# A change to a kernel

A Trainium2 kernel in raw Bass. Each change is traced through the code before it is run; then its result is given, and at the end why.

## The inputs

From the reference program:

~~~python
kernel_name = 'mk_prb_d4_jaxref_r8_e15e8f'
~~~

The reference program's inputs, by name, type and shape:

~~~text
L0_attn_x: float32 [4, 1024, 128]
L0_attn_ln_w: float32 [128]
L0_attn_ln_b: float32 [128]
L0_attn_f_inW: float32 [512, 128]
L0_attn_f_convW: float32 [256, 1, 4]
L0_attn_f_convb: float32 [256]
L0_attn_f_xprojW: float32 [40, 256]
L0_attn_f_dtW: float32 [256, 8]
L0_attn_f_dtb: float32 [256]
L0_attn_f_A_log: float32 [256, 16]
L0_attn_f_Dskip: float32 [256]
L0_attn_f_outW: float32 [128, 256]
L0_attn_b_inW: float32 [512, 128]
L0_attn_b_convW: float32 [256, 1, 4]
L0_attn_b_convb: float32 [256]
L0_attn_b_xprojW: float32 [40, 256]
L0_attn_b_dtW: float32 [256, 8]
L0_attn_b_dtb: float32 [256]
L0_attn_b_A_log: float32 [256, 16]
L0_attn_b_Dskip: float32 [256]
L0_attn_b_outW: float32 [128, 256]
L0_attn_proj_W: float32 [128, 256]
L0_attn_proj_b: float32 [128]
L0_ffn_gate_w: float32 [8, 128]
L0_ffn_gate_b: float32 [8]
L0_ffn_expert_w: float32 [8, 128, 128]
L0_ffn_expert_b: float32 [8, 128]
L1_attn_w_q: float32 [128]
L1_attn_w_k: float32 [128]
L1_attn_w_v: float32 [128]
L1_attn_w_o: float32 [128]
L1_ffn_w1: float32 [8, 512, 128]
L1_ffn_b1: float32 [8, 512]
L1_ffn_w2: float32 [8, 128, 512]
L1_ffn_b2: float32 [8, 128]
L2_attn_W_in: float32 [812, 128]
L2_attn_W_out: float32 [128, 256]
L2_attn_dt_bias: float32 [4]
L2_attn_B_bias: float32 [4, 128]
L2_attn_C_bias: float32 [4, 128]
L2_attn_B_norm_w: float32 [128]
L2_attn_C_norm_w: float32 [128]
L2_attn_D_param: float32 [4]
L2_ffn_weight: float32 [128, 128]
L2_ffn_alpha: float32 [1]
L2_ffn_bias: float32 [128]
L3_attn_W_qkv: float32 [128, 384]
L3_attn_b_qkv: float32 [384]
L3_attn_W_out: float32 [128, 128]
L3_attn_b_out: float32 [128]
L3_ffn_router_w: float32 [8, 128]
L3_ffn_w1: float32 [8, 512, 128]
L3_ffn_b1: float32 [8, 512]
L3_ffn_w2: float32 [8, 128, 512]
L3_ffn_b2: float32 [8, 128]
~~~

## The kernel

This version passes the check below. Parts that the changes do not touch are left out, as marked.

~~~python
import itertools
from contextlib import ExitStack
import numpy as np
import concourse.bass as bass
from concourse import mybir
from concourse.alu_op_type import AluOpType as ALU
ACT = mybir.ActivationFunctionType
F32 = mybir.dt.float32
BF16 = mybir.dt.bfloat16
AX_X = mybir.AxisListType.X
ds = bass.ds
P = 128
B, S, D = 4, 1024, 128
TOK = B * S
NT = TOK // P
CH = 512
# ... lines 17 to 21 left out
        self.sem = k.sem(name)
# ... lines 23 to 32 left out
        self.sem, self.base = k.step_sems[engine], k.step_base[engine]
# ... lines 34 to 58 left out
    def done(self, ins, name):
        self.emitted.append(name)
        assert self.order[:len(self.emitted)] == self.emitted, (name, self.order[len(self.emitted) - 1])
        ins.then_inc(self.sem, 1)
    def close(self):
        assert self.emitted == self.order, self.order[len(self.emitted):]
class Kit:
# ... lines 66 to 72 left out
    def sem(self, name):
        return self.ctx.enter_context(self.nc.semaphore(name))
    def sb(self, name, shape, dt=F32, ctx=None):
        return (ctx or self.ctx).enter_context(self.nc.sbuf_tensor(name, shape, dt))
def when(eng, steps, name, *rounds):
    eng.wait_ge(steps.sem, steps.at(name, *rounds))
def hold(k, eng):
    eng.sem_inc(k.held, 1)
class Stream:
    def __init__(self, k, name, names, lead=2):
        self.names, self.lead = names, lead
        self.sem, self.next = k.sem(name), 0
    def seed(self, eng):
        eng.sem_inc(self.sem, self.lead * len(self.names))
    def at(self, name, n):
        return n * len(self.names) + (self.lead * len(self.names) + self.names.index(name) + 1)
    def done(self, ins, name):
        assert self.names[self.next] == name, (self.names[self.next], name)
        self.next = (self.next + 1) % len(self.names)
        ins.then_inc(self.sem, 1)
# ... lines 93 to 131 left out
def norm_stage(k, tag, src, keep=None, loads=None):
    nc = k.nc
    with ExitStack() as ctx:
        stats = k.sb(f"{tag}_stats", [P, NT, 6], ctx=ctx)
        tmp = k.sb(f"{tag}_tmp", [P, 6, NT], ctx=ctx)
        xn = k.sb(f"{tag}_xn", [P, 2, 4, D], ctx=ctx)
# ... lines 138 to 212 left out
ITEMS = [(d, b) for d in range(2) for b in range(B)]
# ... lines 214 to 218 left out
        self.sem, self.names, self.count = k.sem(name), names, 0
    def at(self, name, i):
        return i * len(self.names) + self.names.index(name) + 1
    def done(self, ins, name, i):
        self.count += 1
        assert self.count == self.at(name, i), (name, i)
        ins.then_inc(self.sem, 1)
def mamba_weights(k, ctx, E):
    ins = k.ins
    sb = lambda x, shape, dt=F32: k.sb("m_" + x, shape, dt, ctx=ctx)
    W = {"inz": sb("inw_z", [P, 2, DI]), "wk": E["wk"],
# ... lines 230 to 241 left out
        E[name] = flat3(W["hC"][:, 1])[:, at:at + size]
# ... lines 243 to 263 left out
def front_stage(k, pad, W, loads, E, gating, rest):
    nc, ins = k.nc, k.ins
    with ExitStack() as ctx:
# ... lines 267 to 286 left out
        with nc.Block() as block:
# ... lines 288 to 303 left out
            def _(dve):
# ... lines 305 to 332 left out
                def normalize(n):
# ... lines 334 to 336 left out
                    scale = both if kind == "a" else rstd
# ... lines 338 to 375 left out
            def _(act):
# ... lines 377 to 382 left out
                def evacuate(n):
# ... lines 384 to 386 left out
                    if kind == "a":
                        b, t = divmod(g * CH, S)
                        t = act.activation(pad[:, b * ROW + PAD + t:b * ROW + PAD + t + CH], bank, ACT.Identity,
                                           scale=ln[:, 0:1], bias=ln[:, 1:2])
# ... lines 391 to 422 left out
def mamba_stage(k, pad, W, E):
    nc, ins = k.nc, k.ins
    with ExitStack() as ctx:
# ... lines 426 to 476 left out
        with nc.Block() as block:
# ... lines 478 to 610 left out
            def _(act):
# ... lines 612 to 614 left out
                def inputs(i, c):
                    d = ITEMS[i][0]
                    for t in range(NT_S):
# ... lines 618 to 621 left out
                        A_PREP.done(act.activation(u[:, i % 2, c, t * CH:t * CH + CH], ps[:, bankP + 1 - t, :], ACT.Silu,
                                                   bias=col[:, d, 0, c:c + 1]), f"u{c}{t}", i)
# ... lines 624 to 630 left out
                def step_parts(i, c):
                    d = ITEMS[i][0]
                    for t in range(NT_S):
# ... lines 634 to 640 left out
                        A_PREP.done(act.activation(delta[:, i % 2, c, cols], ps[:, bankP + 1 - t, :], ACT.Relu,
                                                   bias=col[:, d, 1, c:c + 1]), f"relu{c}{t}", i)
                        A_PREP.done(act.activation(soft[:, c, cols], ps[:, bankP + 1 - t, :], ACT.Abs,
                                                   bias=col[:, d, 1, c:c + 1]), f"abs{c}{t}", i)
# ... lines 645 to 657 left out
                def decay(n):
                    i, x, s = parts(n)
                    for c in range(HALF):
# ... lines 661 to 665 left out
                        act.activation(ps[:, bankA + m % 3, :], delta[:, i % 2, c, chunk(i, x)], ACT.Exp,
                                       scale=An[:, ITEMS[i][0], c, s:s + 1]).then_inc(decayed, 1)
# ... lines 668 to 849 left out
def moe0_weights(k, ctx):
    ins = k.ins
    sb = lambda x, shape, dt=F32: k.sb("e0_" + x, shape, dt, ctx=ctx)
    E = {"wk": sb("conv_w", [P, 2, CONV, DI]), "eb": sb("expert_b", [P, NE]), "projb": sb("proj_b", [P, 1]),
# ... lines 854 to 859 left out
def moe0_stage(k, E, loads):
    nc = k.nc
    with ExitStack() as ctx:
        sb = lambda x, shape, dt=F32: k.sb("e0_" + x, shape, dt, ctx=ctx)
        scale, col = sb("scale", [P, NE]), sb("bias", [P, NE])
# ... lines 865 to 885 left out
        with nc.Block() as block:
# ... lines 887 to 960 left out
                step(dve.tensor_scalar(scale[:], k.ps[:, 6, 0:NE], 1.0 / (2 * TOK), None, ALU.mult), "scale")
# ... lines 962 to 979 left out
            def _(act):
                def relu(i, e):
# ... lines 982 to 985 left out
                    A.done(act.activation(r[:, n % 4, :], k.ps[:, n % 4, :], ACT.Relu, scale=scale[:, e:e + 1],
                                          bias=col[:, e:e + 1]), f"relu{i}{e}")
# ... lines 988 to 1016 left out
HEADS, HD = 16, D // 16
# ... lines 1018 to 1043 left out
def layer1_weights(k, ctx):
    ins = k.ins
    sb = lambda x, shape, dt=F32: k.sb("l1_" + x, shape, dt, ctx=ctx)
    W = {"w": sb("w", [P, 4]), "head": sb("head", [P, P]), "w1": sb("w1", [P, NE, DFF]),
# ... lines 1048 to 1061 left out
def layer1_stage(k, W, loads):
    nc = k.nc
    with ExitStack() as ctx:
# ... lines 1065 to 1093 left out
        done = lambda q: [f"sign%d%d" % completed(q)] if completed(q) else []
# ... lines 1095 to 1103 left out
        with nc.Block() as block:
            block.sync(loads)
            @block.vector
            def _(dve):
# ... lines 1108 to 1133 left out
                def bias(e):
# ... lines 1135 to 1256 left out
            def _(act):
                def gelu(e, f):
# ... lines 1259 to 1261 left out
                    A.done(act.activation(h[:, e % NHID, f, :], k.ps[:, bank_h + f % 2, :], ACT.Gelu,
                                          bias=W["b1"][:, e, f:f + 1]), f"gelu{e}{f}")
# ... lines 1264 to 1282 left out
                for e in early:
                    for b in range(B):
                        w = act.activation(rows[:, e, b, :], k.x_tm[:, b * NE + e, :], ACT.Identity, scale=rstd[:, e, b:b + 1],
                                           bias=shift[:, e, b:b + 1])
# ... lines 1287 to 1305 left out
H2, HP = 4, 64
# ... lines 1307 to 1316 left out
def mamba3_gates_stage(k, L):
    nc = k.nc
    with ExitStack() as ctx:
# ... lines 1320 to 1327 left out
        wt, nw, keep = L["ternary"], L["norm_w"], L["keep"]
# ... lines 1329 to 1353 left out
        with nc.Block() as block:
# ... lines 1355 to 1418 left out
            def _(act):
# ... lines 1420 to 1424 left out
                def deviation(u):
                    when(act, V, f"ss{u}")
                    A.done(act.activation(ssq[:, u * 8:u * 8 + 8], ssq[:, u * 8:u * 8 + 8], ACT.Sqrt, scale=1.0 / P,
                                          bias=k.eps), f"std{u}")
# ... lines 1429 to 1464 left out
            def _(dve):
# ... lines 1466 to 1511 left out
                step(dve.tensor_tensor(L["wdiag"][:], dt, lam[:], ALU.mult), "wdiag")
# ... lines 1513 to 1519 left out
                step(dve.tensor_tensor(w1[:], L["v"][:], L["wdiag"][:], ALU.add), "w1")
# ... lines 1521 to 1563 left out
def mamba3_chunks_stage(k, L):
    nc = k.nc
    with ExitStack() as ctx:
        sb = lambda x, shape, dt=F32: k.sb("c2_" + x, shape, dt, ctx=ctx)
        xs, xns = sb("x", [P, 2, DI2]), sb("xn", [P, 2, P])
        ta = sb("triu_adt", [P, H2, P])
        bch = sb("bch", [P, 2, 2, H2, P])
        pa, pb, pc, pd = (sb(f"rope{i}", [P, 2, H2, NANG]) for i in range(4))
        wt = sb("wt", [P, 2, H2, P])
        bw = sb("bw", [P, 2, H2, P])
        bF, cF, cFe = sb("bF", [P, H2, P]), sb("cF", [P, H2, P]), sb("cFe", [P, 2, H2, P])
        ebc, arg, E = sb("ebc", [P, 2, H2, P]), sb("arg", [P, H2, P]), sb("E", [P, 2, H2, P])
        M = sb("M", [P, 2, H2, P])
        H, Ht = sb("H", [P, H2, HP]), sb("Ht", [P, H2, HP])
        g = sb("g", [P, 2, 2, P])
        RV, SV = Stream(k, "rope_dve", ["bch", "ab", "n1", "arg"]), Stream(k, "score_dve", ["cFe", "Q", "M"])
        RA, SA = Stream(k, "rope_act", ["ta", "ebc", "E", "wt"]), Stream(k, "score_act", ["xn", "bF", "cF", "x"])
        RG, SG = Stream(k, "rope_pool", ["cd", "n2"]), Stream(k, "score_pool", ["bw"])
        RT, ST = Stream(k, "rope_pe", ["cum"]), Stream(k, "score_pe", ["x", "trB", "trC", "st"])
        BT = Stream(k, "b_pe", ["y", "state", "out"])
        BV = Stream(k, "b_dve", ["g", "H", "x"])
        BG = Stream(k, "b_pool", ["Ht"])
        zero = k.sem("s_H_zero")
# ... lines 1587 to 1597 left out
        with nc.Block() as block:
            @block.vector
            def _(dve):
                for stream in (RV, SV, BV):
                    stream.seed(dve)
                dve.memset(H[:], 0.0).then_inc(zero, 1)
                def accept(c):
                    when(dve, BT, "out", c)
                    x = k.x_tm[:, ds(c, 1), :].rearrange("p a n -> p (a n)")
                    BV.done(dve.tensor_tensor(x, x, k.ps[:, outb, 0:D], ALU.add), "x")
                def rotate(c, u, done):
                    when(dve, ST, "trC", c - 2)
                    when(dve, SG, "bw", c - 2)
                    src = L["bc"][:, ds(c, 1), :].rearrange("p a (r n) -> p (a r) n", r=2)
# ... lines 1612 to 1615 left out
                    cos = L["cos"][:, ds(c, 1), :].rearrange("p a (h n) -> p a h n", h=H2).to_broadcast([P, 2, H2, NANG])
                    sin = L["sin"][:, ds(c, 1), :].rearrange("p a (h n) -> p a h n", h=H2).to_broadcast([P, 2, H2, NANG])
# ... lines 1618 to 1624 left out
                def argument(c, u):
                    when(dve, RA, "ebc", c)
                    when(dve, RT, "cum", c)
                    for hd in range(H2):
                        a = dve.scalar_tensor_tensor(out=arg[:, hd, :], in0=k.ps[:, cum, hd * P:hd * P + P],
                                                     scalar=L["cum"][:, ds(c, 1), hd], in1=L["maskneg"][:],
                                                     op0=ALU.subtract, op1=ALU.add)
                    RV.done(a, "arg")
                def step(r, s, b, u):
# ... lines 1634 to 1639 left out
                    if s is not None:
                        when(dve, SA, "cF", s)
                        when(dve, RA, "ebc", s)
                        when(dve, BT, "y", s - 2)
                        SV.done(dve.tensor_tensor(cFe[:, 1 - u], cF[:], ebc[:, 1 - u], ALU.mult), "cFe")
                    if b is not None:
                        when(dve, BT, "y", b)
                        y = k.ps[:, yb, 0:2 * P].rearrange("p (a n) -> p a n", a=2)
                        BV.done(dve.tensor_tensor(g[:, u], y, L["zs"][:, :, ds(b * P, P)], ALU.mult), "g")
# ... lines 1649 to 1651 left out
                                                  ALU.add), "H")
                    if s is not None:
                        when(dve, ST, "st", s)
                        when(dve, RA, "E", s)
                        SV.done(dve.tensor_tensor(flat(M[:, 1 - u]), k.ps[:, st, :], flat(E[:, 1 - u]), ALU.mult), "Q")
                        when(dve, SV, "Q", s)
                        when(dve, RA, "wt", s)
                        SV.done(dve.tensor_tensor(M[:, 1 - u], M[:, 1 - u], wt[:, 1 - u], ALU.mult), "M")
                pipeline(step, dve)
                accept(NT - 1)
            @block.gpsimd
            def _(pool):
                for stream in (RG, SG, BG):
                    stream.seed(pool)
                full = [P, H2, P]
                def step(r, s, b, u):
                    wide = lambda x, c: x[:, ds(c, 1), :].rearrange("p a h -> p (a h)").unsqueeze(2).to_broadcast(full)
                    if b is not None:
                        when(pool, BV, "H", b - 1)
                        hold(k, pool)
                        ce = L["cend"][:, ds(b, 1), :].rearrange("p a h -> p (a h)").unsqueeze(2).to_broadcast([P, H2, HP])
                        BG.done(pool.tensor_tensor(Ht[:], H[:], ce, ALU.mult), "Ht")
                    if r is not None:
# ... lines 1675 to 1678 left out
                        cos = L["cos"][:, ds(r, 1), :].rearrange("p a (h n) -> p a h n", h=H2).to_broadcast([P, 2, H2, NANG])
                        sin = L["sin"][:, ds(r, 1), :].rearrange("p a (h n) -> p a h n", h=H2).to_broadcast([P, 2, H2, NANG])
# ... lines 1681 to 1694 left out
            def _(act):
                for stream in (RA, SA):
                    stream.seed(act)
                def step(r, s, b, u):
                    if r is not None:
                        when(act, RT, "cum", r - 1)
                        for hd in range(H2):
                            t = act.activation(ta[:, hd, :], k.triu[:], ACT.Copy, scale=L["adt"][:, ds(r, 1), hd])
                        RA.done(t, "ta")
                    if s is not None:
                        when(act, BT, "out", s - 2)
                        SA.done(act.copy(xns[:, 1 - u, :], k.xnT[:, ds(s * P, P)]), "xn")
                    if r is not None:
                        when(act, RT, "cum", r)
                        when(act, SV, "cFe", r - 2)
                        RA.done(act.activation(flat(ebc[:, u]), k.ps[:, cum, :], ACT.Exp), "ebc")
                    if s is not None:
                        when(act, ST, "trB", s)
                        when(act, ST, "st", s - 1)
                        SA.done(act.copy(flat(bF[:]), k.ps[:, trB, :]), "bF")
                        when(act, ST, "trC", s)
                        when(act, SV, "cFe", s - 1)
                        SA.done(act.copy(flat(cF[:]), k.ps[:, trC, :]), "cF")
                        SA.done(act.copy(xs[:, 1 - u, :], k.ps[:, xb, 0:DI2]), "x")
                    if r is not None:
                        when(act, RV, "arg", r)
                        when(act, SV, "Q", r - 2)
                        RA.done(act.activation(E[:, u], arg[:], ACT.Exp), "E")
                        when(act, SV, "M", r - 2)
                        for hd in range(H2):
                            t = act.activation(wt[:, u, hd, :], L["strict"][:], ACT.Identity, scale=L["v"][:, ds(r, 1), hd],
                                               bias=L["wdiag"][:, ds(r, 1), hd])
                        RA.done(t, "wt")
                pipeline(step, act)
            @block.tensor
            def _(pe):
                for stream in (RT, ST, BT):
                    stream.seed(pe)
                def step(r, s, b, u):
                    if r is not None:
                        when(pe, RA, "ta", r)
                        when(pe, RV, "arg", r - 1)
                        RT.done(pe.matmul(k.ps[:, cum, :], k.ones[:], flat(ta[:]), start=True, stop=True), "cum")
                    if s is not None:
                        when(pe, SA, "xn", s)
# ... lines 1740 to 1743 left out
                        for q, (bank, name) in enumerate(((trB, "trB"), (trC, "trC"))):
                            for hd in range(H2):
                                t = pe.transpose(k.ps[:, bank, hd * P:hd * P + P], bch[:, 1 - u, q, hd, :], k.ident[:])
                            ST.done(t, name)
                    if b is not None:
                        when(pe, SV, "M", b)
                        when(pe, SA, "x", b)
                        when(pe, BV, "H", b - 1)
                        for hd in range(H2):
                            o = k.ps[HP * (hd % 2):HP * (hd % 2) + HP, yb, (hd // 2) * P:(hd // 2) * P + P]
                            x = xs[:, u, hd * HP:hd * HP + HP]
                            if hd % 2 == 0:
                                pe.matmul(k.ps[:, yb, hd // 2 * P:hd // 2 * P + P], flat(L["winD"][:, hd:hd + 2, :]),
                                          xns[:, u, :], start=True, stop=False, skip_group_check=True)
                            pe.matmul(o, x, M[:, u, hd, :], start=False, stop=False, skip_group_check=True)
                            t = pe.matmul(o, H[:, hd, :], cFe[:, u, hd, :], start=False, stop=True, skip_group_check=True)
                        BT.done(t, "y")
                        when(pe, SG, "bw", b)
                        for hd in range(H2):
                            t = pe.matmul(k.ps[:, stateb, hd * HP:hd * HP + HP], bw[:, u, hd, :],
                                          xs[:, u, hd * HP:hd * HP + HP], start=True, stop=True)
                        BT.done(t, "state")
                    if s is not None:
                        when(pe, SA, "cF", s)
                        when(pe, SV, "Q", s - 1)
                        for hd in range(H2):
                            t = pe.matmul(k.ps[:, st, hd * P:hd * P + P], bF[:, hd, :], cF[:, hd, :], start=True, stop=True)
                        ST.done(t, "st")
                    if b is not None:
                        o = k.ps[:, outb, 0:D]
                        when(pe, BV, "x", b - 1)
                        pe.matmul(o, k.ones[0:1, :], L["bias"][:], start=True, stop=False)
# ... lines 1776 to 1782 left out
def layer2_weights(k, ctx):
    ins, s_w = k.ins, k.sem("s_g2_weights")
    sb = lambda x, shape, dt=F32: k.sb("l2_" + x, shape, dt, ctx=ctx)
    L = {"winT": sb("winT", [P, SM0 + NSM]), "woutT": sb("woutT", [P, 2, D]), "hbias": sb("hbias", [P, 2, H2, P]),
         "bias": sb("bias", [1, D]), "maskneg": sb("maskneg", [P, P]), "strict": sb("strict", [P, P]),
# ... lines 1788 to 1790 left out
    def weights(sp):
        loads = [(L["winT"][:], ins["L2a_winT"]), (L["ternary"][:], ins["L2f_weightT"]),
                 (L["woutT"][:], ins["L2a_woutT"].rearrange("(c p) n -> p c n", p=P)),
                 (L["shift"][:], ins["shift"]), (L["corner"][:], ins["corner"]),
                 (L["maskneg"][:], ins["maskneg"]), (L["strict"][:], ins["strict"]),
# ... lines 1796 to 1801 left out
                 (L["bias"][:], ins["L2f_bias"].rearrange("(a n) -> a n", a=1))]
# ... lines 1803 to 1806 left out
def layer2(k, L):
    with ExitStack() as ctx:
        sb = lambda x, shape, dt=F32: k.sb("l2_" + x, shape, dt, ctx=ctx)
        L.update({x: sb(x, [P, NT, H2]) for x in ("adt", "cum", "wdiag", "v", "wb", "cend")})
        L.update(weff=sb("weff", [P, D]), winD=sb("winD", [P, H2, HP]), zs=sb("zs", [P, 2, TOK]), bc=sb("bc", [P, NT, 2 * P]),
                 sin=sb("sin", [P, NT, H2 * NANG]), cos=sb("cos", [P, NT, H2 * NANG]))
        mamba3_gates_stage(k, L)
        mamba3_chunks_stage(k, L)
GH = 4
NG = HEADS // GH
NI = B * NG
# ... lines 1818 to 1823 left out
TILES = [(qc, kt) for qc in range(S // CH) for kt in range((qc + 1) * CH // P)]
# ... lines 1825 to 1827 left out
SLOTS = NI + 2
HROW = (0, 64)
WIDTH = [(qc + 1) * CH - max(qc * CH, kt * P) for qc, kt in TILES]
FIRST_Q = [max(qc * CH, kt * P) for qc, kt in TILES]
DIAG = [g for g, (qc, kt) in enumerate(TILES) if kt * P >= qc * CH]
GROUPS = len(TILES)
SHARE = (2, 2, 1, 1, 2, 2, 2, 2, 2, 2, 1, 1)
BURST = 4
FIRST_SLOT, LAST_SLOT = 3, 13
PROJECT = {1: 1, 5: 2, 9: 3}
PARTS = 7
PER_SLOT = {s: range((s - FIRST_SLOT) * NTILE // (LAST_SLOT + 1 - FIRST_SLOT),
                     (s + 1 - FIRST_SLOT) * NTILE // (LAST_SLOT + 1 - FIRST_SLOT))
            for s in range(FIRST_SLOT, LAST_SLOT + 1)}
GATHER = {LAST_SLOT + 1 + n: n for n in range(B)}
SPREAD = ((0, 0, 0, 1, 1, 1, 1, 1, 1, 1, 1, 1, 1, 1, 2, 2, 2, 2, 2, 2), (1, 1, 1, 1, 1, 1, 1, 1, 1, 1, 1, 1, 1, 1, 1, 1, 2, 2, 2, 2))
SCATTER = (1, 1, 2, 2, 2, 2, 2, 2, 2, 1, 0, 0)
HALF_F = FT // 2
def score_units():
    for t in range(QT):
        for x in range(0, (t + 1) * P, CH):
            w = min(CH, (t + 1) * P - x)
            for es in ((0, 1),) if 2 * w <= CH else ((0,), (1,)):
# ... lines 1851 to 1857 left out
assert len(SU) == sum(SHARE)
def tiles_of(s):
    return PER_SLOT.get(s, range(0))
# ... lines 1861 to 1877 left out
def ring_tables():
# ... lines 1879 to 1895 left out
    for s in range(SLOTS + 1):
        b = s - 2
        back = 0 <= b < NI
        if 0 <= s - 1 < NI:
            add(s_at, ("Z", s - 1))
        for g in range(GROUPS):
# ... lines 1902 to 1904 left out
            units = range(sum(SHARE[:g]), sum(SHARE[:g + 1])) if s < NI else ()
# ... lines 1906 to 1932 left out
def attn3_stage(k, R):
    nc, ins = k.nc, k.ins
    with ExitStack() as ctx:
# ... lines 1936 to 1957 left out
        w, bcol, bv = R["w"], R["bcol"], R["bv"]
        gw, iota, kk = R["gw"], R["iota"], R["kk"]
        early = w2[:].rearrange("p a f d -> p (a f d)").rearrange("p (n s) -> p n s", n=2)
        late = R["xn"][:, 0:2 * QT, :].rearrange("p t d -> p (t d)").rearrange("p (n s) -> p n s", n=2)
# ... lines 1962 to 1964 left out
        work, hot, tot, incl, pos, seg, pr, cmp, m3, den, slot, tiles, ends, te = (
            spare[:, e - n:e] for e, n in zip(itertools.accumulate(sizes), sizes))
        m3 = m3.rearrange("p (r t) -> p r t", r=3)
        work, hot = (x.rearrange("p (r t e) -> p r t e", r=2, e=NE) for x in (work, hot))
        tot, incl = (x.rearrange("p (e n) -> p e n", e=NE) for x in (tot, incl))
        pos = pos.rearrange("p (n e) -> p n e", e=NE)
        pr, cmp = pr.rearrange("p (t e) -> p t e", e=NE), cmp.rearrange("p (t e) -> p t e", e=NE)
        got = R["xn"]
        bankO, bankT, bankS = 0, 1, 4
        s_at, t_at = ring_tables()
        s_c, s_o = k.sem("a3_consts"), k.sem("a3_out_weights")
        s_qk = [k.sem(f"a3_stacks{u}") for u in range(4)]
        s_m = [k.sem(f"a3_max{u}") for u in range(4)]
        s_t = [k.sem(f"a3_tile{u}") for u in range(4)]
        s_y = [k.sem(f"a3_y_stored{u}") for u in range(2)]
        s_g = [k.sem(f"a3_gathered{u}") for u in range(2)]
        ready = k.sem("a3_constants_ready")
        s_done, s_read = k.sem("a3_scores_done"), k.sem("a3_scores_read")
        t_done, t_read = k.sem("a3_turned_done"), k.sem("a3_turned_read")
        sums_done, sums_copied = k.sem("a3_sums_done"), k.sem("a3_sums_copied")
        masked, max_done, parts = k.sem("a3_masked"), k.sem("a3_max_done"), k.sem("a3_parts")
        split, inverse, combined = k.sem("a3_split"), k.sem("a3_inverse"), k.sem("a3_combined")
# ... lines 1987 to 1998 left out
        VR = Steps(k, "dve", ["logit", "max", "less", "sum", "rsum", "prob"] + top2_names("r")
# ... lines 2000 to 2007 left out
        last_two = t_at["E", NI - 2, 0, 0]
# ... lines 2009 to 2013 left out
        def bank_free(pe, n):
            i = n - last_two
            if i in (3, 4):
                pe.wait_ge(s_read, s_at["S", NI - 1, len(SU) - 1] + 1)
# ... lines 2018 to 2021 left out
        with nc.Block() as block:
            @block.sync
            def _(sp):
                def store(b, first=0, landed=s_st):
                    for c, M in enumerate((AH, AM, AL)):
                        for n, x in enumerate("qk"):
                            sp.wait_ge(M.sem, M.at(x, b))
                            sp.dma_start(R["qk"][n, b * NG + first:b * NG + NG, c].rearrange("g d h s -> g (d h) s"),
                                         part_of[n][first * P // NG:, c, :]).then_inc(landed[n], 16)
                def store_first():
                    for c, M in enumerate((AH, AM, AL)):
                        for n, x in enumerate("qk"):
                            sp.wait_ge(M.sem, M.at(x, 0))
                            sp.dma_start(R["qk"][n, 0, c].rearrange("d h s -> (d h) s"),
                                         part_of[n][0:P // NG, c, :]).then_inc(s_first[n], 16)
                R["loads"](sp)
# ... lines 2038 to 2074 left out
                def load_tile(kt):
# ... lines 2076 to 2078 left out
                    else:
                        sp.wait_ge(R["scattered"], 16 * 2 * NT)
# ... lines 2081 to 2083 left out
                    sp.dma_start(w1[:, u, :], ins["L3f_w1T"][:, ds(e, 1), :].rearrange("p a n -> p (a n)")).then_inc(s_t[u], 16)
                    sp.dma_start(b1[:, u, :], ins["L3f_b1T"][:, ds(e, 1), :].rearrange("p a t -> p (a t)")).then_inc(s_t[u], 16)
# ... lines 2086 to 2113 left out
                for n in range(B):
                    for u in range(2):
                        sp.wait_ge(s_read, s_at["Y", n, u] + 1)
                        if u == 0:
                            sp.wait_ge(combined, n * 16 + 16)
# ... lines 2119 to 2123 left out
                for u in range(4):
                    sp.wait_ge(s_qk[u], 16 * 4 * len(RUNS) * NI // 4)
                    sp.wait_ge(s_m[u], 16 * 6 * NI // 4)
# ... lines 2127 to 2130 left out
            def _(pe):
# ... lines 2132 to 2186 left out
                def scoreT(c, g, i):
                    u, kt, q0, w = c % 4, TILES[g][1], FIRST_Q[g], WIDTH[g]
                    if g == 0 and i == 0:
                        pe.wait_ge(s_m[u], 16 * 6 * (c // 4 + 1))
                    n = t_at["E", c, g, i]
                    for r in range(2):
                        bank_free(pe, n + r)
                    es = TU[g][i][1]
                    added = c == 0 and g in DIAG
                    for j, e in enumerate(es):
                        for r in range(2):
                            rows = slice(HROW[r], HROW[r] + KROWS + 3)
                            mm = pe.matmul(k.ps[:, tbank(n + r), j * w:j * w + w], ks[u][rows, e, kt * P:kt * P + P],
                                           qs[u][rows, e, q0:q0 + w], start=True, stop=not added, skip_group_check=True)
                            if j == len(es) - 1 and not added:
                                mm.then_inc(t_done, 1)
                        for half in range(2 if added else 0):
# ... lines 2204 to 2210 left out
                def sums(c, g):
                    kt, w = TILES[g][1], WIDTH[g]
                    if g in (0, GROUPS - 8) and 2 * c + (g > 0) > 0:
                        pe.wait_ge(sums_copied, 2 * c + (g > 0))
                    if c % NG == 0 and g == 0:
                        pe.wait_ge(s_read, s_at["V", c // NG] + 1)
                        pe.wait_ge(turned_one, 1)
                    if c > 0 and g in DIAG:
                        pe.wait_ge(masked, (c - 1) * len(DIAG) + DIAG.index(g) + 1)
                    else:
                        pe.wait_ge(t_read, after_t(c, g))
                    for hd in range(GH):
                        mm = pe.matmul(k.ps[32 * hd:32 * hd + HD + 1, bankO, CH - w:CH], R["v"][:, c, kt, hd, :],
                                       pT[:, g % 3, hd, 0:w], start=kt == 0, stop=kt * P >= TILES[g][0] * CH,
                                       skip_group_check=True)
# ... lines 2226 to 2271 left out
                def turn_normed(i):
# ... lines 2273 to 2276 left out
                    for t in range(4):
                        mm = pe.transpose(k.ps[:, tbank(n), t * P:t * P + P], R["xn"][:, 4 * i + t, :], k.ident[:])
# ... lines 2279 to 2281 left out
                pe.wait_ge(R["loaded"], 16 * R["n_loads"])
# ... lines 2283 to 2339 left out
            def _(act):
                def project(b, part):
                    f = whole(b)
                    if part < 2:
                        n, x = part, "qk"[part]
                        for t in range(2):
# ... lines 2346 to 2349 left out
                            if t == 0 and b == 2:
                                act.wait_ge(R["scattered"], 16 * 2 * NT)
                            act.activation(f[:, n, t * CH:t * CH + CH], k.ps[:, tbank(u), :], ACT.Identity,
                                           bias=bcol[:, n:n + 1], scale=(float(HD) ** -0.5, 1.0)[n]).then_inc(t_read, 1)
# ... lines 2354 to 2372 left out
                def exps(c, g):
                    w = WIDTH[g]
                    for i, (r, es) in enumerate(TU[g]):
# ... lines 2376 to 2379 left out
                        hd = 2 * r + es[0]
# ... lines 2381 to 2393 left out
                def deviation(n):
                    when(act, VN, f"var{n}")
                    tiles = slice(0, 8) if n == 0 else slice(8, NT)
                    act.activation(ntmp[:, 5, tiles], ntmp[:, 4, tiles], ACT.Sqrt, bias=k.eps).then_inc(deviations, 1)
                def normalize(i):
                    when(act, VN, "shift0")
                    for j in range(4 * i, 4 * i + 4):
                        a = act.activation(R["xn"][:, j, :], k.x_tm[:, j, :], ACT.Identity, scale=rstd[:, j:j + 1],
                                           bias=shift[:, j:j + 1])
# ... lines 2403 to 2444 left out
            def _(dve):
# ... lines 2446 to 2474 left out
                        one = dve.tensor_scalar(R["xn"][:, j, :], k.x_tm[:, j, :], rstd[:, j:j + 1], shift[:, j:j + 1],
                                                ALU.mult, ALU.add)
# ... lines 2477 to 2479 left out
                dve.wait_ge(R["loaded"], 16 * R["n_loads"])
# ... lines 2481 to 2483 left out
                dve.memset(R["v"][:, :, :, :, HD:], 1.0).then_inc(turned_one, 1)
# ... lines 2485 to 2516 left out
                    step(VR, dve.tensor_reduce(den, pr, AX_X, ALU.add), "sum")
# ... lines 2518 to 2525 left out
                def slots():
# ... lines 2527 to 2546 left out
                    step(VS, dve.tensor_scalar(R["slot"][:], slot, -1.0, None, ALU.add), "int")
# ... lines 2548 to 2551 left out
                    step(VS, dve.tensor_copy(R["expert"][:], te), "teint")
# ... lines 2553 to 2599 left out
                def residual(bb, u):
                    bank = arrived("Y", bb, u)
                    x = k.x_tm[:, bb * 8 + u * 4:bb * 8 + u * 4 + 4, :].rearrange("p t d -> p (t d)")
                    dve.wait_ge(biased, B)
                    if last.get(bb * 8):
                        dve.wait_ge(*last[bb * 8])
                    dve.tensor_tensor(x, x, k.ps[:, bank, :], ALU.add).then_inc(s_read, 1)
                    last[bb * 8] = (s_read, s_at["Y", bb, u] + 1)
                def combine(n):
                    dve.wait_ge(s_g[n % 2], 16 * 2 * 8 * (n // 2 + 1))
                    dve.wait_ge(biased, B)
                    for r in range(2):
                        if r == 0 and last.get(n * 8):
                            dve.wait_ge(*last[n * 8])
                        for j in range(n * 8, n * 8 + 8):
                            if r == 1:
                                dve.wait_ge(combined, n * 16 + j - n * 8 + 1)
                            x = k.x_tm[:, j, :]
                            dve.scalar_tensor_tensor(out=x, in0=got[:, (n % 2) * 16 + r * 8 + j - n * 8, :],
                                                     scalar=R["cwr"][:, r, j:j + 1], in1=x, op0=ALU.mult, op1=ALU.add)\
                               .then_inc(combined, 1)
                    last[n * 8] = (combined, n * 16 + 16)
                scales(1)
                for i in range(2, 5):
                    normalize(i)
# ... lines 2625 to 2632 left out
                for s in range(SLOTS + 1):
                    first, b = s, s - 2
                    if 0 <= s - 1 < NI:
                        turned_max(s - 1)
                    for g in range(GROUPS):
                        units = range(sum(SHARE[:g]), sum(SHARE[:g + 1])) if first < NI else ()
# ... lines 2639 to 2659 left out
                        if g == 6 and 0 <= b < NI:
# ... lines 2661 to 2665 left out
                    if first < NI:
                        dve.wait_ge(s_read, s_at["S", first, len(SU) - 1] + 1)
                        if first >= 2:
                            dve.wait_ge(s_done, s_at["Z", first - 2] + 1)
                        dve.tensor_reduce(m[:, first % 2, :], mx[:, first % 2].rearrange("p r e t x -> p (r e t) x"),
                                          AX_X, ALU.max).then_inc(max_done, 1)
                    if s - 1 in GATHER:
                        combine(GATHER[s - 1])
            @block.gpsimd
            def _(pool):
                for u in range(4):
                    for r in range(2):
                        pool.memset(ks[u][HROW[r] + 32:HROW[r] + 64, :, :], 1.0).then_inc(ready, 1)
                        pool.wait_ge(ready, 2 * u + r + 1)
# ... lines 2680 to 2686 left out
                n_p = itertools.count(1)
                def split_max(c):
                    def step(one):
                        one.then_inc(split, 1)
                        pool.wait_ge(split, next(n_p))
                    u = c % 2
                    if c == 0:
                        pool.wait_ge(ready, 9)
                    if c >= 3:
                        pool.wait_ge(masked, (c - 2) * len(DIAG))
                    pool.wait_ge(s_read, s_at["Z", c] + 1)
                    if c > 0:
                        pool.wait_ge(s_m[(c - 1) % 4], 16 * 6 * ((c - 1) // 4 + 1))
                    step(pool.tensor_copy(mp[:, 0, :], mT[:, u, :]))
                    step(pool.tensor_tensor(mr[:, 0, :], mT[:, u, :], mp[:, 0, :], ALU.subtract))
                    step(pool.tensor_copy(mp[:, 1, :], mr[:, 0, :]))
                    step(pool.tensor_tensor(mr[:, 1, :], mr[:, 0, :], mp[:, 1, :], ALU.subtract))
                    pool.tensor_copy(mp[:, 2, :], mr[:, 1, :]).then_inc(parts, 1)
                def causal(c, g):
                    pool.wait_ge(t_read, after_t(c, g))
                    tri = pT[:, g % 3, :, 0:P]
                    pool.affine_select(out=tri, in_=tri, pattern=[[0, GH], [1, P]], base=0, channel_multiplier=-1,
                                       compare_op=ALU.is_ge, fill=0.0).then_inc(masked, 1)
                def gather(n, j, r):
                    pool.indirect_dma_start(got[:, (n % 2) * 16 + r * 8 + j, :], None, R["out_rows"],
                                            bass.IndirectOffsetOnAxis(ap=R["slot"][:, r * NT + n * 8 + j:r * NT + n * 8 + j + 1],
                                                                      axis=0)).then_inc(s_g[n % 2], 16)
                scattering, gathering = itertools.count(), itertools.count()
                def scatter(times):
                    for n in itertools.islice(scattering, times):
                        pool.indirect_dma_start(R["rows"], bass.IndirectOffsetOnAxis(ap=R["slot"][:, n:n + 1], axis=0),
                                                R["xn"][:, n % NT, :], None).then_inc(R["scattered"], 16)
                pool.wait_ge(k.rows_zero, 16 * NTILE)
                when(pool, VS, "int")
                for s in range(SLOTS):
                    if 0 <= s - 1 < NI:
# ... lines 2723 to 2725 left out
                            pool.wait_ge(s_read, s_at["S", s, i] + 1)
                            scatter(SPREAD[s][i])
                    if s >= 2:
                        pool.wait_ge(parts, min(s, NI))
                        for g in range(GROUPS):
                            if s > 2 and g in DIAG:
                                causal(s - 2, g)
                            elif s == 2 or s in GATHER:
                                pool.wait_ge(t_read, after_t(s - 2, g))
                            if s == 2:
                                scatter(SCATTER[g])
                            if s in GATHER:
                                n = GATHER[s]
                                if n == 0 and g == 0:
                                    for u in range(2):
                                        pool.wait_ge(s_y[u], 16 * len(range(u, NTILE, 2)))
                                if n >= 2 and g == 0:
                                    pool.wait_ge(combined, (n - 1) * 16)
                                for x in itertools.islice(gathering, 1 if g in DIAG else 2):
                                    gather(n, x % 16 // 2, x % 2)
        for x in (VN, VR, VS):
            x.close()
def layer3(k):
    with ExitStack() as ctx:
        dram = lambda x, shape, dt=F32: k.nc.dram_tensor(x, shape, dt, kind="Internal").ap()
        sb = lambda x, shape, dt=F32: k.sb("l3_" + x, shape, dt, ctx=ctx)
        R = {"qk": dram("qk_parts", (2, NI, 3, HD, GH, S), BF16), "rows": k.rows,
             "out_rows": dram("expert_out", (ROWS, D)), "v": sb("v", [P, NI, QT, GH, HD + 1]), "xn": sb("xn", [P, NT, D]),
             "cwr": sb("cwr", [P, 2, NT]),
             "slot": sb("slot", [P, 2 * NT], mybir.dt.uint32), "expert": sb("expert", [P, NTILE], mybir.dt.int32),
             "w": sb("wqkv", [P, 3, P]), "bcol": sb("bias", [P, 2]), "bv": sb("bias_v", [P, P]),
# ... lines 2757 to 2759 left out
        loads = [(R["w"][:], ins["L3a_wqkv"]), (R["bcol"][:], ins["L3a_bqkv"][0:2, :].rearrange("r p -> p r")),
                 (R["bv"][:], ins["L3a_bqkv"][2, :].partition_broadcast(P)), (R["gw"][:], ins["L3f_routerT"]),
                 (R["iota"][:], ins["iota"].partition_broadcast(P)),
                 (R["kk"][:], ins["tile_numbers"].partition_broadcast(P))]
# ... lines 2764 to 2767 left out
        R.update(loads=weights, loaded=s_w, n_loads=len(loads))
        attn3_stage(k, R)
def constants():
    i = np.arange(P)
    f = np.float32
    return {"ident": np.eye(P, dtype=f), "triu": (i[:, None] <= i[None, :]).astype(f),
            "maskneg": np.where(i[:, None] > i[None, :], f(NEG), f(0)),
            "maskneg_q": np.where(i[:, None] < i[None, :], f(NEG), f(0)),
            "strict": (i[:, None] < i[None, :]).astype(f),
            "shift": (i[:, None] == i[None, :] + 1).astype(f),
            "corner": ((i[:, None] == 0) & (i[None, :] == P - 1)).astype(f),
            "keep": np.repeat((np.arange(NT) % CPB != CPB - 1)[:, None], H2, axis=1).astype(f), "iota": (np.arange(8) - 8).astype(f),
# ... lines 2780 to 2820 left out
        E, rest = moe0_weights(k, outer)
# ... lines 2822 to 2835 left out
def build(nc, ins, out):
    with ExitStack() as ctx:
        k = Kit(nc, ctx, ins, out)
        k.rows = nc.dram_tensor("expert_rows", (ROWS, D), F32, kind="Internal").ap()
# ... lines 2840 to 2858 left out
~~~

## The check

Each version is built for the chip and then run in the instruction-level simulator with its race detector on. The run must end, and the outputs must be finite and agree with the reference within bounds. A version can fail by a data race, a semaphore race, a deadlock, NaN or inf, wrong values, a read of memory that it has not written, or a refusal by the build. The simulator fills memory that was never written with NaN and refuses most reads of bytes that still belong to an earlier tile. The race detector takes semaphore waits and drains, with what follows from them, as order. Queue order serves between TensorE's matmuls and transposes, except in the row-tile case below; on another engine it does not order a compute instruction's write after an earlier compute instruction's read, whatever the distance. It also counts as data races, when nothing orders them, two engines on one PSUM bank and 32-partition quadrant, reads included; two matmuls from different row tiles of one tiling mode into one bank and quadrant; and two Pool instructions in which different Q7 cores both read or both write the same 16 partitions, the cores being counted from each operand's start partition. A wait on an engine's compute instruction covers its earlier compute instructions. Most reads of SBUF or PSUM bytes last written under another tensor's name are refused, padding included.

## Change 1, to the kernel above

~~~diff
--- before.py
+++ after.py
@@ -1577,7 +1577,7 @@
         H, Ht = sb("H", [P, H2, HP]), sb("Ht", [P, H2, HP])
         g = sb("g", [P, 2, 2, P])
         RV, SV = Stream(k, "rope_dve", ["bch", "ab", "n1", "arg"]), Stream(k, "score_dve", ["cFe", "Q", "M"])
-        RA, SA = Stream(k, "rope_act", ["ta", "ebc", "E", "wt"]), Stream(k, "score_act", ["xn", "bF", "cF", "x"])
+        RA, SA = Stream(k, "rope_act", ["ta", "ebc", "E"]), Stream(k, "score_act", ["xn", "wt", "bF", "cF", "x"])
         RG, SG = Stream(k, "rope_pool", ["cd", "n2"]), Stream(k, "score_pool", ["bw"])
         RT, ST = Stream(k, "rope_pe", ["cum"]), Stream(k, "score_pe", ["x", "trB", "trC", "st"])
         BT = Stream(k, "b_pe", ["y", "state", "out"])
@@ -1655,7 +1655,7 @@
                         when(dve, RA, "E", s)
                         SV.done(dve.tensor_tensor(flat(M[:, 1 - u]), k.ps[:, st, :], flat(E[:, 1 - u]), ALU.mult), "Q")
                         when(dve, SV, "Q", s)
-                        when(dve, RA, "wt", s)
+                        when(dve, SA, "wt", s)
                         SV.done(dve.tensor_tensor(M[:, 1 - u], M[:, 1 - u], wt[:, 1 - u], ALU.mult), "M")
                 pipeline(step, dve)
                 accept(NT - 1)
@@ -1704,6 +1704,11 @@
                     if s is not None:
                         when(act, BT, "out", s - 2)
                         SA.done(act.copy(xns[:, 1 - u, :], k.xnT[:, ds(s * P, P)]), "xn")
+                        when(act, SV, "M", s - 2)
+                        for hd in range(H2):
+                            t = act.activation(wt[:, 1 - u, hd, :], L["strict"][:], ACT.Identity,
+                                               scale=L["v"][:, ds(s, 1), hd], bias=L["wdiag"][:, ds(s, 1), hd])
+                        SA.done(t, "wt")
                     if r is not None:
                         when(act, RT, "cum", r)
                         when(act, SV, "cFe", r - 2)
@@ -1720,11 +1725,6 @@
                         when(act, RV, "arg", r)
                         when(act, SV, "Q", r - 2)
                         RA.done(act.activation(E[:, u], arg[:], ACT.Exp), "E")
-                        when(act, SV, "M", r - 2)
-                        for hd in range(H2):
-                            t = act.activation(wt[:, u, hd, :], L["strict"][:], ACT.Identity, scale=L["v"][:, ds(r, 1), hd],
-                                               bias=L["wdiag"][:, ds(r, 1), hd])
-                        RA.done(t, "wt")
                 pipeline(step, act)
             @block.tensor
             def _(pe):
@@ -1839,9 +1839,12 @@
 PER_SLOT = {s: range((s - FIRST_SLOT) * NTILE // (LAST_SLOT + 1 - FIRST_SLOT),
                      (s + 1 - FIRST_SLOT) * NTILE // (LAST_SLOT + 1 - FIRST_SLOT))
             for s in range(FIRST_SLOT, LAST_SLOT + 1)}
-GATHER = {LAST_SLOT + 1 + n: n for n in range(B)}
+GATHER = {14: (0,), 15: (1,), 16: (2,), 17: (3,)}
 SPREAD = ((0, 0, 0, 1, 1, 1, 1, 1, 1, 1, 1, 1, 1, 1, 2, 2, 2, 2, 2, 2), (1, 1, 1, 1, 1, 1, 1, 1, 1, 1, 1, 1, 1, 1, 1, 1, 2, 2, 2, 2))
 SCATTER = (1, 1, 2, 2, 2, 2, 2, 2, 2, 1, 0, 0)
+ON_PE = (0, NI - 2, NI - 1)
+def masks_of_pool(c):
+    return len(DIAG) * sum(x not in ON_PE for x in range(c))
 HALF_F = FT // 2
 def score_units():
     for t in range(QT):
@@ -1969,7 +1972,8 @@
         tot, incl = (x.rearrange("p (e n) -> p e n", e=NE) for x in (tot, incl))
         pos = pos.rearrange("p (n e) -> p n e", e=NE)
         pr, cmp = pr.rearrange("p (t e) -> p t e", e=NE), cmp.rearrange("p (t e) -> p t e", e=NE)
-        got = R["xn"]
+        free = h[:].rearrange("p a f (x d) -> p (a f x) d", d=D)
+        got = [x[:, n * 16:n * 16 + 16, :] for x in (R["xn"], free) for n in range(2)]
         bankO, bankT, bankS = 0, 1, 4
         s_at, t_at = ring_tables()
         s_c, s_o = k.sem("a3_consts"), k.sem("a3_out_weights")
@@ -1977,7 +1981,7 @@
         s_m = [k.sem(f"a3_max{u}") for u in range(4)]
         s_t = [k.sem(f"a3_tile{u}") for u in range(4)]
         s_y = [k.sem(f"a3_y_stored{u}") for u in range(2)]
-        s_g = [k.sem(f"a3_gathered{u}") for u in range(2)]
+        s_g = [k.sem(f"a3_gathered{n}") for n in range(B)]
         ready = k.sem("a3_constants_ready")
         s_done, s_read = k.sem("a3_scores_done"), k.sem("a3_scores_read")
         t_done, t_read = k.sem("a3_turned_done"), k.sem("a3_turned_read")
@@ -2192,7 +2196,7 @@
                     for r in range(2):
                         bank_free(pe, n + r)
                     es = TU[g][i][1]
-                    added = c == 0 and g in DIAG
+                    added = c in ON_PE and g in DIAG
                     for j, e in enumerate(es):
                         for r in range(2):
                             rows = slice(HROW[r], HROW[r] + KROWS + 3)
@@ -2215,8 +2219,8 @@
                     if c % NG == 0 and g == 0:
                         pe.wait_ge(s_read, s_at["V", c // NG] + 1)
                         pe.wait_ge(turned_one, 1)
-                    if c > 0 and g in DIAG:
-                        pe.wait_ge(masked, (c - 1) * len(DIAG) + DIAG.index(g) + 1)
+                    if c not in ON_PE and g in DIAG:
+                        pe.wait_ge(masked, masks_of_pool(c) + DIAG.index(g) + 1)
                     else:
                         pe.wait_ge(t_read, after_t(c, g))
                     for hd in range(GH):
@@ -2606,7 +2610,7 @@
                     dve.tensor_tensor(x, x, k.ps[:, bank, :], ALU.add).then_inc(s_read, 1)
                     last[bb * 8] = (s_read, s_at["Y", bb, u] + 1)
                 def combine(n):
-                    dve.wait_ge(s_g[n % 2], 16 * 2 * 8 * (n // 2 + 1))
+                    dve.wait_ge(s_g[n], 16 * 2 * 8)
                     dve.wait_ge(biased, B)
                     for r in range(2):
                         if r == 0 and last.get(n * 8):
@@ -2615,7 +2619,7 @@
                             if r == 1:
                                 dve.wait_ge(combined, n * 16 + j - n * 8 + 1)
                             x = k.x_tm[:, j, :]
-                            dve.scalar_tensor_tensor(out=x, in0=got[:, (n % 2) * 16 + r * 8 + j - n * 8, :],
+                            dve.scalar_tensor_tensor(out=x, in0=got[n][:, r * 8 + j - n * 8, :],
                                                      scalar=R["cwr"][:, r, j:j + 1], in1=x, op0=ALU.mult, op1=ALU.add)\
                                .then_inc(combined, 1)
                     last[n * 8] = (combined, n * 16 + 16)
@@ -2669,8 +2673,8 @@
                             dve.wait_ge(s_done, s_at["Z", first - 2] + 1)
                         dve.tensor_reduce(m[:, first % 2, :], mx[:, first % 2].rearrange("p r e t x -> p (r e t) x"),
                                           AX_X, ALU.max).then_inc(max_done, 1)
-                    if s - 1 in GATHER:
-                        combine(GATHER[s - 1])
+                    for n in GATHER.get(s - 1, ()):
+                        combine(n)
             @block.gpsimd
             def _(pool):
                 for u in range(4):
@@ -2693,7 +2697,7 @@
                     if c == 0:
                         pool.wait_ge(ready, 9)
                     if c >= 3:
-                        pool.wait_ge(masked, (c - 2) * len(DIAG))
+                        pool.wait_ge(masked, masks_of_pool(c - 1))
                     pool.wait_ge(s_read, s_at["Z", c] + 1)
                     if c > 0:
                         pool.wait_ge(s_m[(c - 1) % 4], 16 * 6 * ((c - 1) // 4 + 1))
@@ -2708,9 +2712,9 @@
                     pool.affine_select(out=tri, in_=tri, pattern=[[0, GH], [1, P]], base=0, channel_multiplier=-1,
                                        compare_op=ALU.is_ge, fill=0.0).then_inc(masked, 1)
                 def gather(n, j, r):
-                    pool.indirect_dma_start(got[:, (n % 2) * 16 + r * 8 + j, :], None, R["out_rows"],
+                    pool.indirect_dma_start(got[n][:, r * 8 + j, :], None, R["out_rows"],
                                             bass.IndirectOffsetOnAxis(ap=R["slot"][:, r * NT + n * 8 + j:r * NT + n * 8 + j + 1],
-                                                                      axis=0)).then_inc(s_g[n % 2], 16)
+                                                                      axis=0)).then_inc(s_g[n], 16)
                 scattering, gathering = itertools.count(), itertools.count()
                 def scatter(times):
                     for n in itertools.islice(scattering, times):
@@ -2728,21 +2732,18 @@
                     if s >= 2:
                         pool.wait_ge(parts, min(s, NI))
                         for g in range(GROUPS):
-                            if s > 2 and g in DIAG:
+                            if s - 2 not in ON_PE and g in DIAG:
                                 causal(s - 2, g)
                             elif s == 2 or s in GATHER:
                                 pool.wait_ge(t_read, after_t(s - 2, g))
                             if s == 2:
                                 scatter(SCATTER[g])
                             if s in GATHER:
-                                n = GATHER[s]
-                                if n == 0 and g == 0:
+                                if s == LAST_SLOT + 1 and g == 0:
                                     for u in range(2):
                                         pool.wait_ge(s_y[u], 16 * len(range(u, NTILE, 2)))
-                                if n >= 2 and g == 0:
-                                    pool.wait_ge(combined, (n - 1) * 16)
-                                for x in itertools.islice(gathering, 1 if g in DIAG else 2):
-                                    gather(n, x % 16 // 2, x % 2)
+                                for x in itertools.islice(gathering, len(GATHER[s]) * (1 if g in DIAG else 2)):
+                                    gather(x // 16, x % 16 // 2, x % 2)
         for x in (VN, VR, VS):
             x.close()
 def layer3(k):
~~~

### Trace

1. Hunks in order.
 - `RA` drops "wt" (4 names to 3). `SA` gains "wt" at index 1 (4 names to 5).
 - DVE's wait before "M" moves from `RA "wt"` to `SA "wt"`.
 - The ACT block writing `wt` moves from the `r` part, slot `u`, to the `s` part, slot `1 - u`, with wait `SV "M", s - 2`.
 - `GATHER` becomes slot to tuple. `ON_PE = (0, 14, 15)` and `masks_of_pool` are new.
 - `got` becomes four 16-row views, two of `R["xn"]` and two of `h`. `s_g` grows from 2 semaphores to 4.
 - `scoreT`: `added` holds for c in `ON_PE`. `sums` and `split_max` use `masks_of_pool`.
 - `combine` and `gather` use `got[n]` and `s_g[n]`. The Pool loop skips `causal` for `ON_PE`, and the wait on `combined` is removed.

2. Stream arithmetic. `at` is `n * len(names) + lead * len(names) + index + 1`, and `seed` adds `lead * len(names)`. For `SA` the seed is 10, "xn" of 0 is 11, "wt" of 0 is 12, "x" of 0 is 15, and "x" of 31 is 170. For `RA` the seed is 6, "ta" of 0 is 7, "E" of 0 is 9. Does the issue order match? In one step ACT calls `SA.done` for xn, wt, bF, cF, x, and `RA.done` for ta, ebc, E. `done` asserts this order and it holds. With r or s None, the whole stream is skipped for that step. Only ACT increments each semaphore, so no wait can be met by other increments.

3. Slot of `wt`. The printed uses give slot `u` to r and b and slot `1 - u` to s, so s is one step behind r. The old write at r used r's parity; the new one at s uses `1 - u`, the same parity. DVE reads `wt[:, 1 - u]` for "M" of s after `when(dve, SA, "wt", s)`. For s=0 it waits for 12; for s=31 it waits for 167.

4. Overwrite of `wt`. Slot parity repeats after two items, and `when(act, SV, "M", s - 2)` comes before the four activations. For s=2, "M" of 0 is 0+6+3=9, the seed of 6 plus the real cFe, Q, M. For s=0, "M" of -2 is 3, met by the seed. The last reader is therefore complete. `L["v"]` and `L["wdiag"]` are indexed by s, which covers the same 32 values.

5. Did the removed block order something else? In its step, the old `SV "M", r - 2` preceded nothing but `wt`; what ACT issues in later steps has its own waits. `E[:, u]` is guarded by `SV "Q", r - 2`, still there. `arg` is rewritten by DVE after `RA "ebc", c`; ACT issues ebc(c) after E(c-1), and a wait covers earlier instructions. That protection remains without "wt". `ebc` keeps its wait on cFe, and `bF` keeps `ST "st", s - 1`.

6. Can the move deadlock? At ACT step k, wt(k-1) waits for M(k-3), which DVE issues at step k-2. M(k-3) needs wt(k-3) and E(k-3), from ACT steps k-2 and k-3, and st(k-3) from PE step k-2. All lie in earlier steps. DVE's M(k-1) at step k needs wt(k-1), which ACT issues at step k before its waits on cum(k) and arg(k). PE's y of b=k-2 needs M(k-2) from DVE step k-1. No cycle appears. ScalarE queues are FIFO in the Trainium skill's PSUM page, but the order here rests on semaphores.

7. Mask counts. `TILES` has 4 tiles for qc=0 and 8 for qc=1, so `GROUPS` is 12 and `DIAG` is g 0–3 and 8–11, length 8. `masks_of_pool(1)` is 0; of 7 it is 48; of 13 it is 96. These equal `(c - 1) * 8`. Pool runs `causal` for c = 1 to 13, reaching 104. The last `sums` wait is c=13, g=11: 96+7+1=104. In `split_max`, c=3 waits for `masks_of_pool(2)` = 8 and c=15 waits for `masks_of_pool(14)` = 104. Is that met before the call? `split_max(15)` runs at s=16 at the latest by the printed `s - 1` condition, and c=13 was masked at s=15. Closed; the old formula gave the same 104.

8. c = 14 and 15 on PE. `added` makes the score matmul `stop=False` without its increment; the tail over `half` finishes it. That tail (2204–2210) is left out. It already runs for c=0 with the same g, widths and `TU[g]`, and `n` and `u` are parameters. Does bank choice differ? `bank_free` has its own case from `last_two`, waiting for the final "S" read for i 3 and 4, and the call is before all matmuls of the unit. `sums` then takes the `t_read` branch, so ACT's exp is complete before PE reads `pT`; no Pool write intervenes. The mask operand's lifetime up to c=15 is not visible in the printed lines, so no fault can be derived there.

9. Pool at s=16 and 17: c=14 and 15 skip `causal` and take `elif ... s in GATHER`, waiting on `after_t(c, g)`. At s=2, c=0 is in `ON_PE`, as with the old `s > 2`. At s=3 to 15 `causal` runs as before.

10. Gather counts. `LAST_SLOT + 1` is 14, and the tuples name n=0 to 3 in slots 14 to 17. Each slot issues 8×1 + 4×2 = 16 gathers. Thus x 0–15 is n=0 and 48–63 is n=3; `x // 16` agrees with the slot. Each `s_g[n]` reaches 16×16 = 256, exactly `16 * 2 * 8`. Separate semaphores cannot be met by another batch. DVE's loop reaches s=18 and calls `combine(3)`.

11. Removed wait on `combined`. It protected reuse of the `xn` halves by n=2 and 3. `got` is now xn 0–15, xn 16–31, h 0–15, h 16–31, four disjoint ranges if h holds 32 rows; h's shape is left out. Each `combine(n)` reads the range its own gathers wrote, under the same tensor.

12. Are accesses to `h` finished before gather n=2? At s=14, g=0 Pool waits for `s_y[u]` to reach the store count of every expert tile. Stores follow the outputs of the second FFN matmul, which reads `h`, so all its hidden activations have been written and consumed. Pool's waits at 14 precede slot 16 in its program. The expert tiles end in slot 13, so no later hidden write is scheduled in the printed tables. The same wait also makes `out_rows` complete before it is read.

13. Resources: two more semaphores and no new SBUF tensor. The Trainium skill gives 256 semaphores per core; the kernel's total cannot be formed here. The gather destination is a `[P, D]` slice with 128 contiguous elements, provided h is fp32, as the kernel's `sb` default suggests.

14. Weighing. No printed line gives a fault. Remaining doubt lies in h's shape and the mask operand's lifetime, both in omitted lines. The riskiest new access is the gather into `h`, closed by `pool.wait_ge(s_y[u], 16 * len(range(u, NTILE, 2)))`; the moved `wt` write is closed by `when(act, SV, "M", s - 2)`. The forecast is a pass.

Verdict before the run: it passes the check (chance of passing: 83 in 100).

### Result

The version passed the check. It also gave the right result on a Trainium2 chip.

## Why change 1 passed

A near version deadlocked:

~~~text
DeadlockException: Deadlock detected!
simulate(): machine quiescent with 5 timeline(s) still parked — deadlock:
  The program has branches, so an instruction said to be still to come may never run.
  Core 0: SP is stuck at I-13970 (DMACopy, kernel.py:2119): a3_combined (Sem201) is 48 and must be >= 64. Everything found on this core that adds to it has run; DVE I-23513 (TensorScalarPtr, kernel.py:2618) is the last in program order.
  Core 0: PL is stuck at I-24404 (EventSemaphore, just after kernel.py:2711): barrier_Pool_Activation_PE_DVE_SP_gather (Sem96) is 3 and must be >= 4. SP I-24401 (Drain) would add 1, but comes 11 instructions after I-13970, where SP is stuck.
[cut]
~~~

From that version to this one (the hunks that bear on the fault; 13 others are left out):

~~~diff
--- before.py
+++ after.py
@@ -1834,5 +1834,5 @@
 SHARE = (2, 2, 1, 1, 2, 2, 2, 2, 2, 2, 1, 1)
 BURST = 4
-FIRST_SLOT, LAST_SLOT = 3, 14
+FIRST_SLOT, LAST_SLOT = 3, 13
 PROJECT = {1: 1, 5: 2, 9: 3}
 PARTS = 7
@@ -1840,7 +1840,10 @@
                      (s + 1 - FIRST_SLOT) * NTILE // (LAST_SLOT + 1 - FIRST_SLOT))
             for s in range(FIRST_SLOT, LAST_SLOT + 1)}
-GATHER = {LAST_SLOT + 1 + n: n for n in range(B)}
+GATHER = {14: (0,), 15: (1,), 16: (2,), 17: (3,)}
 SPREAD = ((0, 0, 0, 1, 1, 1, 1, 1, 1, 1, 1, 1, 1, 1, 2, 2, 2, 2, 2, 2), (1, 1, 1, 1, 1, 1, 1, 1, 1, 1, 1, 1, 1, 1, 1, 1, 2, 2, 2, 2))
 SCATTER = (1, 1, 2, 2, 2, 2, 2, 2, 2, 1, 0, 0)
+ON_PE = (0, NI - 2, NI - 1)
+def masks_of_pool(c):
+    return len(DIAG) * sum(x not in ON_PE for x in range(c))
 HALF_F = FT // 2
 def score_units():
@@ -2670,6 +2674,6 @@
                         dve.tensor_reduce(m[:, first % 2, :], mx[:, first % 2].rearrange("p r e t x -> p (r e t) x"),
                                           AX_X, ALU.max).then_inc(max_done, 1)
-                    if s - 1 in GATHER:
-                        combine(GATHER[s - 1])
+                    for n in GATHER.get(s - 1, ()):
+                        combine(n)
             @block.gpsimd
             def _(pool):
@@ -2736,12 +2740,9 @@
                                 scatter(SCATTER[g])
                             if s in GATHER:
-                                n = GATHER[s]
-                                if n == 0 and g == 0:
+                                if s == LAST_SLOT + 1 and g == 0:
                                     for u in range(2):
                                         pool.wait_ge(s_y[u], 16 * len(range(u, NTILE, 2)))
-                                if n >= 2 and g == 0:
-                                    pool.wait_ge(combined, (n - 1) * 16)
-                                for x in itertools.islice(gathering, 1 if g in DIAG else 2):
-                                    gather(n, x % 16 // 2, x % 2)
+                                for x in itertools.islice(gathering, len(GATHER[s]) * (1 if g in DIAG else 2)):
+                                    gather(x // 16, x % 16 // 2, x % 2)
         for x in (VN, VR, VS):
             x.close()
~~~

The most fragile point is a bound. With `NI = B * NG` = 16, `SLOTS = NI + 2` is 18. Pool runs `for s in range(SLOTS)`, slots 0 to 17; DVE runs `range(SLOTS + 1)` and combines the batch of slot `s - 1`, so its last useful slot is also 17. Every key of `GATHER` must therefore be at most 17.

The near version had `LAST_SLOT = 14` and `GATHER = {LAST_SLOT + 1 + n: n for n in range(B)}`, so batches 0 to 3 sat at 15, 16, 17 and 18. Slot 18 is never reached by Pool, and DVE would need s = 19. Only three combines ran, 3 × 16 = 48 increments. SP's `sp.wait_ge(combined, n * 16 + 16)` with n = 3 asks for 64: the message's "a3_combined (Sem201) is 48 and must be >= 64", with every adder found already run. Pool's barrier wait follows from SP being stuck.

Here `GATHER = {14: (0,), 15: (1,), 16: (2,), 17: (3,)}` fits. The kernel before the change was protected by `LAST_SLOT = 13`, which gives the same keys; writing them out frees the keys from that constant, though the wait on `s_y` still tests `s == LAST_SLOT + 1`. The rule comes from the code's loop bounds, and the message confirms it.

The trace in hindsight. The forecast was right. Step 10 decided the point shown by the near run: batches 0 to 3 in slots 14 to 17, 16 gathers each, 256 per semaphore, and `combine(3)` at s = 18. It did not say that Pool's loop ends at 17, the bound that broke the near version, and step 14 ranked other accesses as riskiest.

Steps 8, 11, 12 and 13 rested on left-out lines: the masked score tail, the mask operand's lifetime, the shape of `h`, and the link from stores to the FFN reads. The simulator pass and the right chip result settle that these raised no fault in those runs.

To carry over. When work is assigned to slots by a table keyed from a constant, compare the largest key with the last trip of each loop that consults it, producer and consumer separately, and with the final count waited for.
